# A change to a kernel

A Trainium2 kernel in raw Bass. Each change is traced through the code before it is run; then its result is given, and at the end why.

## The inputs

From the reference program:

~~~python
kernel_name = 'mk_early_fusion_d1_tok_img1024_r4_e8c935'
~~~

The reference program's inputs, by name, type and shape:

~~~text
x: float32 [32, 3, 64, 64]
txt: float32 [32, 32, 256]
L0_tok_ln1_w: float32 [768]
L0_tok_W: float32 [256, 768]
L0_tok_ln2_w: float32 [256]
L0_attn_Wq: float32 [256, 256]
L0_attn_bq: float32 [256]
L0_attn_Wk: float32 [256, 256]
L0_attn_bk: float32 [256]
L0_attn_Wv: float32 [256, 256]
L0_attn_bv: float32 [256]
L0_attn_Wo: float32 [256, 256]
L0_attn_bo: float32 [256]
L0_attn_Wks: float32 [256]
L0_attn_bks: float32 []
L0_ffn_shared_w1: float32 [256, 1024]
L0_ffn_shared_b1: float32 [1024]
L0_ffn_shared_w2: float32 [1024, 256]
L0_ffn_shared_b2: float32 [256]
L0_ffn_router_w: float32 [256, 8]
L0_ffn_router_b: float32 [8]
L0_ffn_exp_w1: float32 [8, 256, 1024]
L0_ffn_exp_b1: float32 [8, 1024]
L0_ffn_exp_w2: float32 [8, 1024, 256]
L0_ffn_exp_b2: float32 [8, 256]
~~~

## The kernel

This version passes the check below. Parts that the changes do not touch are left out, as marked.

~~~python
from contextlib import ExitStack
import numpy as np
import concourse.bass as bass
from concourse import mybir
F32 = mybir.dt.float32
BF16 = mybir.dt.bfloat16
F32R = mybir.dt.float32r
I32 = mybir.dt.int32
U32 = mybir.dt.uint32
ALU = mybir.AluOpType
ACT = mybir.ActivationFunctionType
AX = mybir.AxisListType
P = 128
# ... lines 14 to 18 left out
D = 256
KD = D // P
# ... lines 21 to 23 left out
FF = 1024
KF = FF // P
EXPERTS, TOP = 8, 2
EPS = 1e-5
TOKENS = IMAGES * SEQ
TILES = TOKENS // P
ROUNDS = 4
R_IMG = IMAGES // ROUNDS
R_TOK = R_IMG * SEQ
R_TILES = R_TOK // P
UNITS = 8
SLOT_TILES = TOP * TOKENS // P + EXPERTS - 1
ALL_TILES = TILES + SLOT_TILES
FIRST = TILES // 2
SORTED = FIRST + SLOT_TILES
ORDERS = EXPERTS + 2
RING = 2
W1_AT, W2_AT = 0, KD * FF
SPLIT = W2_AT + KF * D
# ... lines 43 to 49 stand in the diff
        self.engine, self.sem, self.n, self.base = engine, sem, 0, 0
    def ends(self, ins):
        ins.then_inc(self.sem, 1)
        self.n += 1
        return self
    def settled(self):
        self.engine.wait_ge(self.sem, self.base + self.n)
    def loop(self, i, first, per_round):
        self.base, self.n = first + i * per_round, 0
    def leave(self, first, per_round, rounds):
        assert self.n == per_round, (self.n, per_round)
        self.base, self.n = 0, first + per_round * rounds
def program(nc, a, out):
    ctx = ExitStack()
    with ctx:
        def sb(name, shape, dt=F32):
            return ctx.enter_context(nc.sbuf_tensor(name, shape, dt))
# ... lines 67 to 70 left out
        own = dram("own", [TOKENS, D])
        rows = dram("rows", [SLOT_TILES * P, D])
        ys = dram("ys", [SLOT_TILES * P, D])
        ps = ctx.enter_context(nc.psum_tensor("ps", [P, 8, 512], F32))
# ... lines 75 to 78 left out
        tri = sb("tri", [P, P], BF16)
        ones = sb("ones", [P, P], BF16)
        small = sb("small", [P, 64])
# ... lines 82 to 117 left out
        g_idf = sb("g_idf", [P, R_TILES, TOP])
        pick = sb("pick", [P, TOP, TILES, EXPERTS])
        gate = sb("gate", [P, TILES, TOP])
        cnt = sb("cnt", [P, TILES, EXPERTS], BF16)
        n_e = sb("n_e", [P, EXPERTS])
        n_cmp = sb("n_cmp", [P, EXPERTS, TILES])
        n_til = sb("n_til", [P, EXPERTS])
        one8 = sb("one8", [P, EXPERTS])
        end = sb("end", [P, EXPERTS])
        base = sb("base", [P, EXPERTS])
        where = sb("where", [P, TILES, EXPERTS])
        wsel = sb("wsel", [P, TILES, EXPERTS])
        slot_f = sb("slot_f", [P, TOP, TILES])
        slot_i = sb("slot_i", [P, TOP, TILES], I32)
        t_cmp = sb("t_cmp", [1, SLOT_TILES, EXPERTS - 1])
        order_f = sb("order_f", [1, ALL_TILES])
        at_f = sb("at_f", [1, ALL_TILES])
        need = sb("need", [1, ALL_TILES], I32)
        at = sb("at", [1, ALL_TILES], I32)
        t_alt = sb("t_alt", [1, SLOT_TILES, EXPERTS - 1])
        free_f = sb("free_f", [1, EXPERTS])
        free_i = sb("free_i", [1, 2, EXPERTS], I32)
        with ExitStack() as early:
            def sb_early(name, shape):
                return early.enter_context(nc.sbuf_tensor(name, shape, F32))
            px = sb_early("px", [P, ROUNDS, PD])
# ... lines 144 to 149 stand in the diff
                return middle.enter_context(nc.sbuf_tensor(name, shape, F32))
            qx = sb_middle("qx", [P, 2, KD, R_IMG, 2, SEQ])
            k_t = sb_middle("k_t", [P, 2, KD, R_TOK])
            v = sb_middle("v", [P, 2, R_IMG // 2, D])
        hp = sb("hp", [P, FF])
        hg = sb("hg", [P, FF])
        h_hi = sb("h_hi", [P, KF, P], F32R)
# ... lines 157 to 163 stand in the diff
        S = {n: sem(n) for n in (
            "c0_loaded", "c_loaded", "px0_loaded", "px_loaded", "tw_loaded", "tri_loaded", "w_loaded", "txt_loaded", "raw1_loaded", "raw2_loaded",
            "b1_0", "b1_1", "b2_0", "b2_1", "w_hi", "w_lo", "pad_set",
            "zeroed", "zero_set", "ones_set", "vec", "pool", "ve_tok", "rstd_tok", "ve_tail", "rstd_tail",
            "w_put", "pn_ready", "pn_tr", "pn_put", "tok_mm", "tok_taken", "tok_done",
            "ve_ready", "rstd_ready", "xn_ready", "xn_tr", "xn_put", "proj", "q_put", "k_put", "v_mm", "v_put",
            "scores", "logits", "shifted", "expd", "recip", "probs", "pr_tr", "pt_put", "av", "o_put",
            "wo_mm", "hb_ready", "h_new", "xf_ready", "xf_kept", "xf_tr", "xf_put", "rt_mm", "rt_read", "rt_lg", "rt_exp",
            "xf_stored", "rank_mm", "cnt_ready", "slots_ready", "scattered", "w1_ready", "w2_ready",
            "xs_loaded", "x_tr", "x_high", "x_put", "l1", "hp_ready", "gelu", "h_tr", "ht_hi", "ht_put", "l2", "y_ready",
# ... lines 174 to 176 left out
        SIDE_BANK = {"T": (6, 7, 6), "W": (7, 6, 7), "Q": (6, 7), "X": (6, 7, 6), "R": (7,), "K": (6, 7), "V": (6, 7)}
        def xn_puts(i, n):
            return KD * ((R_TILES + 1) * i + (n + 1 if n else 0))
        COMBINED = [j for b in range(FIRST) for j in (b, FIRST + b)]
        block = ctx.enter_context(nc.Block())
        C_LOADS = 8
        def weights_of(o):
            if o in (0, ORDERS - 1):
# ... lines 185 to 193 left out
        def _(sp):
            sp.dma_start(px[:, 0], a["patches"][0:P, :]).then_inc(S["px0_loaded"], 16)
            sp.dma_start(tw_t[:], a["tok_w"].rearrange("(k p) d -> p k d", p=P)).then_inc(S["tw_loaded"], 16)
            for i in range(1, ROUNDS):
                sp.dma_start(px[:, i], a["patches"][P * i:P * (i + 1), :]).then_inc(S["px_loaded"], 16)
            for n, name in enumerate(("wq", "wk", "wv", "wo")):
                sp.dma_start(w_t[:, n], a[name].rearrange("(k p) d -> p k d", p=P)).then_inc(S["w_loaded"], 16)
            for i in range(ROUNDS):
                sp.dma_start(h[:, R_TILES * i + 1:R_TILES * i + 3, :],
                             a["txt"].rearrange("b s d -> (b s) d")[2 * P * i:2 * P * (i + 1)]
# ... lines 204 to 214 stand in the diff
            def load(t, table, row, first=False):
                if not first:
                    sp.wait_ge(S["x_tr"], t)
                sp.dma_start(xs[:], table[bass.ds(row, 1)].rearrange("o p d -> (o p) d")).then_inc(S["xs_loaded"], 16)
# ... lines 219 to 226 stand in the diff
                load(FIRST + n, rows_t, n)
# ... lines 228 to 233 stand in the diff
            for n in range(4, FIRST):
                load(SORTED + n, own_t, FIRST + n)
            for n, j in enumerate(COMBINED):
                sp.wait_ge(S["combined"], n + 1)
                sp.dma_start(tile_rows(out, j), h[:, j, :]).then_inc(S["out_stored"], 16)
            sp.wait_ge(S["out_stored"], 16 * TILES)
        @block.gpsimd
        def _(pool):
# ... lines 242 to 244 left out
            g.memset(one8[:], 1.0).then_inc(S["ones_set"], 1)
            g.memset(pr[:], 0.0).then_inc(S["pool"], 1)
            g.memset(xn_t[:, :, :, SEQ:], 0.0).then_inc(S["ones_set"], 1)
            g.memset(order_f[:], 0.0).then_inc(S["ones_set"], 1)
            g.memset(at_f[:], 0.0).then_inc(S["ones_set"], 1)
            W_DST = ((raw[:, W1_AT:W2_AT].rearrange("p (k f) -> p k f", k=KD), S["raw1_loaded"]),
                     (raw[:, W2_AT:SPLIT].rearrange("p (k d) -> p k d", k=KF), S["raw2_loaded"]))
            def load_raw(o, layer):
                dst, loaded = W_DST[layer]
                g.dma_start(dst, weights_of(o)[layer].rearrange("(k p) c -> p k c", p=P)).then_inc(loaded, 16)
            def load_bias(o, layer):
                dst, loaded = ((b1s, b1_loaded), (b2s, b2_loaded))[layer]
                g.dma_start(dst[:, o % RING, :], weights_of(o)[2 + layer].partition_broadcast(P))\
                    .then_inc(loaded[o % RING], 16)
# ... lines 259 to 261 left out
            def high_part(dst, piece):
                g.tensor_scalar(dst(0), piece, 1.0, 0.0, ALU.mult, ALU.add).then_inc(S["w_hi"], 1)
            def low_part(dst, piece, n):
                pool.wait_ge(S["w_hi"], n + 1)
                g.tensor_tensor(dst(SPLIT), piece, dst(0).bitcast(F32), ALU.subtract).then_inc(S["w_lo"], 1)
            PIECES = SPLIT // PIECE
            def split_layer(o, layer):
                pool.wait_ge(W_DST[layer][1], 16 * (o + 1))
# ... lines 270 to 273 left out
                pool.wait_ge(S["w_lo"], PIECES * o + PIECES // 2 * (layer + 1))
            def tell_weights(o, layer):
                pool.wait_ge((b1_loaded, b2_loaded)[layer][o % RING], 16 * (o // RING + 1))
                pool.sem_inc((S["w1_ready"], S["w2_ready"])[layer], 1)
            def inverse_root(n, k, ready="ve_ready", done="rstd_ready", first=0):
                pool.wait_ge(S[ready], k)
                g.tensor_tensor(rstd[:, first:n], ve[:, first:n], half[:, first:n], ALU.pow).then_inc(S[done], 1)
# ... lines 281 to 294 left out
            def head_bias(i):
                pool.wait_ge(S["xn_ready"], R_TILES * (i + 1))
                for n in range(R_TILES):
                    h_n = h[:, R_TILES * i + n, :]
                    g.tensor_tensor(h_n, h_n, bo[:], ALU.add).then_inc(S["hb_ready"], 1)
            def multiply(n):
# ... lines 301 to 304 left out
                g.tensor_tensor(pr[:, n % 2, :, 0:SEQ], lg[:, n % 2],
                                rs[:, n % 2].unsqueeze(2).broadcast_to([2 * SEQ, 8, SEQ]), ALU.mult)\
# ... lines 307 to 313 left out
            for i in range(ROUNDS):
                before, after = i > 0, i + 1 < ROUNDS
                dst, piece = split_piece(0, i)
                for u in range(UNITS):
# ... lines 318 to 322 left out
                    if u == 3:
                        if i == 0:
                            for layer in range(2):
                                pool.wait_ge(W_DST[layer][1], 16)
                        high_part(dst, piece)
                    if u == 4:
                        low_part(dst, piece, i)
                    if before and u == 5:
                        tail_root(i - 1)
# ... lines 332 to 344 stand in the diff
            pool.wait_ge(S["xf_kept"], TILES)
            for j in range(TILES):
                for c in range(TOP):
                    g.indirect_dma_start(rows, bass.IndirectOffsetOnAxis(slot_i[:, c, j:j + 1], 0),
                                         xf[:, j, :], None).then_inc(S["scattered"], 16)
            for o in range(1, ORDERS):
                for layer in range(2):
                    if o >= RING:
                        gone = (S["hp_ready"], S["y_ready"])[layer]
                        if o == RING:
                            pool.wait_ge(gone, (2 - layer) * FIRST)
                        else:
                            e_ = o - RING - 1
                            done = pool.value_load(free_i[0:1, 1 - layer, e_:e_ + 1], min_val=FIRST,
                                                   max_val=2 * ALL_TILES)
                            pool.wait_ge(gone, done)
                            g.tensor_tensor(pad[0:1, o:o + 1], half[0:1, 0:1], half[0:1, 1:2], ALU.add)\
                                .then_inc(S["pad_set"], 1)
                        load_bias(o, layer)
                    split_layer(o, layer)
                    tell_weights(o, layer)
                    if o + 1 < ORDERS:
                        load_raw(o + 1, layer)
            pool.wait_ge(S["y_stored"], 16 * SLOT_TILES)
# ... lines 369 to 376 left out
        def _(act):
# ... lines 378 to 387 left out
            act.dma_start(rows.rearrange("(t p) d -> p t d", p=P)[:],
                          xf_s[:, 0, :].unsqueeze(1).broadcast_to([P, SLOT_TILES, D])).then_inc(S["zeroed"], 16)
            act.wait_ge(S["pool"], 2)
            s.activation(pad[0:1, 0:1], half[0:1, 0:1], ACT.Exp).then_inc(S["pad_set"], 1)
            act.wait_ge(S["ones_set"], 4)
# ... lines 393 to 419 left out
            def ffn_input(i, n):
                act.wait_ge(S["xf_tr"], R_TILES * i + n + 1)
                s.copy(xf_t[:, n].rearrange("p k c -> p (k c)"), ps[:, SIDE_BANK["X"][n], 0:KD * P])\
                    .then_inc(S["xf_put"], 1)
            def router_exp(i):
                act.wait_ge(S["rt_lg"], i + 1)
                s.activation(g_exp[:], g_lg[:], ACT.Exp).then_inc(S["rt_exp"], 1)
# ... lines 427 to 430 left out
            for i in range(ROUNDS):
                before, after = i > 0, i + 1 < ROUNDS
                for u in range(UNITS):
                    put(UNITS * i + u - 2)
                    exps(UNITS * i + u)
                    if u == 1:
                        if i > 1:
                            router_exp(i - 2)
# ... lines 439 to 442 left out
                            xn_tile(i + 1, n)
                    if after and u in (6, 7):
                        keys(i + 1, u - 6)
                    if before and u == 7:
                        for n in range(R_TILES):
                            ffn_input(i - 1, n)
# ... lines 449 to 457 stand in the diff
            def h_evac(t):
                for n in range(2):
                    act.wait_ge(S["h_tr"], 2 * t + n + 1)
                    s.copy(h_hi[:, 4 * n:4 * n + 4].rearrange("p k c -> p (k c)"), ps[:, 2 + n, :])\
                        .then_inc(S["ht_hi"], 1)
            def gelu(t):
# ... lines 464 to 480 stand in the diff
                gelu(t)
            t = ALL_TILES - 1
            h_evac(t - 1)
            gelu(t)
            h_evac(t)
        @block.vector
        def _(dve):
            e = nc.vector
            ch = Chain(dve, S["vec"])
            def variance(parts, i, sources):
                for c, src in enumerate(sources):
                    ch.ends(e.bn_stats(bn[:, parts * i + c, :], src))
            def pixels(i):
                return [px[:, i, PD // 2 * c:PD // 2 * (c + 1)] for c in range(2)]
            def settle(first, last, parts):
                ch.settled()
                for i in range(first, last):
                    ch.ends(e.bn_aggr(mv[:, i, :], bn[:, parts * i:parts * (i + 1), :]))
                ch.settled()
                e.tensor_scalar(ve[:, first:last], mv[:, first:last, 1], EPS, None, ALU.add)\
                    .then_inc(S["ve_tok"], 1)
            def scale_patches(i):
                e.tensor_scalar(pn[:, i, :], px[:, i, :], mv[:, i, 0:1], rstd[:, i:i + 1], ALU.subtract, ALU.mult)\
# ... lines 504 to 545 left out
            def spread(i, signal):
# ... lines 547 to 553 left out
                e.tensor_scalar(ve[:, 0:R_TILES], mv[:, 0:R_TILES, 1], EPS, None, ALU.add).then_inc(S[signal], 1)
            def normalise(i, dst, signal):
                for n in range(R_TILES):
                    e.tensor_scalar(dst[:, n, :], h[:, R_TILES * i + n, :], mv[:, n, 0:1], rstd[:, n:n + 1],
                                    ALU.subtract, ALU.mult).then_inc(S[signal], 1)
# ... lines 559 to 568 left out
            def shift(n):
# ... lines 570 to 578 left out
                e.tensor_tensor(lg[:, b], lg[:, b], mx[:, b].unsqueeze(2).broadcast_to([2 * SEQ, 8, SEQ]),
                                ALU.subtract).then_inc(S["shifted"], 1)
# ... lines 581 to 588 left out
            def select(i, g):
                dve.wait_ge(S["av"], UNITS * i + 4 * g + 4)
                reach(dve, S["wo_mm"], R_TILES * i)
                for k in range(KD):
                    o2 = ps[:, 4:6, :].rearrange("p c (a x) -> p (c a) x", a=2)[:, :, 2 * SEQ * k:2 * SEQ * (k + 1)]\
                        .rearrange("p b (a q) -> p b a q", a=2)
                    odd = o_odd[:, k].rearrange("p (b q) -> p b q", b=4)
                    reach(dve, S["o_put"], 8 * i + 4 * g + 2 * k - 2)
                    ch.ends(e.tensor_scalar(odd, o2[:, :, 1, :],
                                            parity[:, 1:2], vcols[:, 10 + k:11 + k], ALU.mult, ALU.add))
                    ch.settled()
                    for dst, at_q, n_q in (
                            (o_t[:, k, 0, 4 * IMG_TOK * g:4 * IMG_TOK * (g + 1)], 0, IMG_TOK),
                            (o_t[:, k, 1 + g, :], IMG_TOK, TXT_TOK)):
                        e.scalar_tensor_tensor(
                            dst.rearrange("p (b q) -> p b q", b=4), o2[:, :, 0, at_q:at_q + n_q], parity[:, 0:1],
                            odd[:, :, at_q:at_q + n_q], ALU.mult, ALU.add).then_inc(S["o_put"], 1)
            def residual(i, n):
                dve.wait_ge(S["hb_ready"], R_TILES * (i + 1))
                dve.wait_ge(S["wo_mm"], R_TILES * i + n + 1)
                h_n = h[:, R_TILES * i + n, :]
                e.tensor_tensor(h_n, ps[:, SIDE_BANK["W"][n], 0:D], h_n, ALU.add).then_inc(S["h_new"], 1)
            def tail_spread(i):
                dve.wait_ge(S["h_new"], R_TILES * (i + 1))
                spread(i, "ve_tail")
            def tail_normalise(i):
                dve.wait_ge(S["zeroed"], 16)
                dve.wait_ge(S["rstd_tail"], i + 1)
                reach(dve, S["xf_kept"], R_TILES * i)
                normalise(i, xf_s, "xf_ready")
# ... lines 619 to 622 left out
            def router_logits(i):
                dve.wait_ge(S["rt_mm"], i + 1)
                e.tensor_tensor(g_lg[:], ps[:, SIDE_BANK["R"][0], 0:R_TILES * EXPERTS]
                                .rearrange("p (n e) -> p n e", e=EXPERTS),
                                rb[:].unsqueeze(1).broadcast_to(R8), ALU.add).then_inc(S["rt_read"], 1)
                dve.wait_ge(S["rt_read"], i + 1)
                step(e.reduce_max(g_red[:], g_lg[:], AX.X))
                e.tensor_tensor(g_lg[:], g_lg[:], g_red[:].unsqueeze(2).broadcast_to(R8), ALU.subtract)\
                    .then_inc(S["rt_lg"], 1)
            def choose(i):
                dve.wait_ge(S["rt_exp"], i + 1)
                step(e.reduce_sum(g_red[:], g_exp[:], AX.X))
                step(e.reciprocal(g_rec[:], g_red[:]))
                step(e.tensor_tensor(g_prob[:], g_exp[:], g_rec[:].unsqueeze(2).broadcast_to(R8), ALU.mult))
                for n in range(R_TILES):
                    ch.ends(e.max(g_max[:, n], g_prob[:, n]))
                ch.settled()
                for n in range(R_TILES):
                    ch.ends(e.max_index(g_idx[:, n], g_max[:, n], g_prob[:, n]))
                step(e.tensor_tensor(g_red[:], g_max[:, :, 0], g_max[:, :, 1], ALU.add))
                step(e.tensor_scalar(g_red[:], g_red[:], 1e-9, None, ALU.add))
                ch.ends(e.tensor_copy(g_idf[:], g_idx[:, :, 0:TOP]))
                step(e.reciprocal(g_rec[:], g_red[:]))
                ch.ends(e.tensor_tensor(gate[:, R_TILES * i:R_TILES * (i + 1), :], g_max[:, :, 0:TOP],
                                        g_rec[:].unsqueeze(2).broadcast_to([P, R_TILES, TOP]), ALU.mult))
                for c in range(TOP):
                    e.tensor_tensor(pick[:, c, R_TILES * i:R_TILES * (i + 1), :],
                                    small[:, 43:43 + EXPERTS].unsqueeze(1).broadcast_to(R8),
                                    g_idf[:, :, c:c + 1].broadcast_to(R8), ALU.is_equal).then_inc(S["cnt_ready"], 1)
                ch.settled()
                dve.wait_ge(S["cnt_ready"], TOP * (i + 1))
# ... lines 654 to 668 left out
            e.memset(ones[:], 1.0).then_inc(S["tok_done"], 1)
            queries(0, 1)
            for i in range(ROUNDS):
                before, after = i > 0, i + 1 < ROUNDS
                for u in range(UNITS):
                    if u == 6:
                        select(i, 0)
# ... lines 676 to 679 left out
                    if i > 1 and u == 0:
                        router_logits(i - 2)
                    if after and u == 1:
                        head_normalise(i + 1)
                    if i > 1 and u == 1:
                        choose(i - 2)
                    if before and u == 2:
                        select(i - 1, 1)
                    if before and u == 4:
                        residual(i - 1, 0)
                        residual(i - 1, 1)
                    if before and u == 5:
                        residual(i - 1, 2)
                        tail_spread(i - 1)
                    if after and u in (5, 6):
                        queries(i + 1, u - 5)
# ... lines 696 to 762 stand in the diff
                e.tensor_tensor(x_lo[:].rearrange("p k c -> p (k c)"), ps[:, 5, 0:KD * P],
                                x_hi[:].rearrange("p k c -> p (k c)").bitcast(F32), ALU.subtract)\
                    .then_inc(S["x_put"], 1)
            def bias1(t, started=True):
                s_ = slot_of(t)
                for n in range(2):
                    dve.wait_ge(S["l1"], 2 * t + n + 1)
                    if started:
                        dve.wait_ge(S["gelu"], 2 * t - 1 + n)
                    e.tensor_tensor(hp[:, 512 * n:512 * (n + 1)], ps[:, n, :],
                                    b1s[:, bass.ds(s_, 1), 512 * n:512 * (n + 1)]
                                    .rearrange("p o f -> p (o f)"), ALU.add).then_inc(S["hp_ready"], 1)
            def h_evac(t):
                for n in range(2):
                    dve.wait_ge(S["ht_hi"], 2 * t + n + 1)
                    e.tensor_tensor(h_lo[:, 4 * n:4 * n + 4].rearrange("p k c -> p (k c)"), ps[:, 2 + n, :],
                                    h_hi[:, 4 * n:4 * n + 4].rearrange("p k c -> p (k c)").bitcast(F32),
                                    ALU.subtract).then_inc(S["ht_put"], 1)
            def bias2(t):
                s_ = slot_of(t)
                dve.wait_ge(S["l2"], t + 1)
                e.tensor_tensor(y[:], ps[:, 4, 0:D], b2s[:, bass.ds(s_, 1), :]
                                .rearrange("p o f -> p (o f)"), ALU.add).then_inc(S["y_ready"], 1)
            def shared_out(t, h_j):
                ch.settled()
                bias2(t)
                dve.wait_ge(S["y_ready"], t + 1)
                ch.ends(e.tensor_tensor(h_j, h_j, y[:], ALU.add))
            def sorted_out(t):
                dve.wait_ge(S["y_stored"], 16 * (t - FIRST))
                bias2(t)
            def combine(n):
                j = COMBINED[n]
                dve.wait_ge(yr_loaded[n % 2], 16 * TOP * (n // 2 + 1))
                ch.settled()
                ch.ends(e.scalar_tensor_tensor(h[:, j, :], yr[:, n % 2, 0, :], gate[:, j, 0:1], h[:, j, :],
                                               ALU.mult, ALU.add))
# ... lines 800 to 819 stand in the diff
            bias2(FIRST)
            h_evac(FIRST + 1)
            with dve.Fori(FIRST + 3, SORTED + 2) as t:
                bias1(t)
                x_evac(t + 1)
                sorted_out(t - 2)
                h_evac(t - 1)
            dve.wait_ge(S["y_stored"], 16 * SLOT_TILES)
            for t in range(SORTED + 2, ALL_TILES + 2):
                if t < ALL_TILES:
                    bias1(t)
                if t + 1 < ALL_TILES:
                    x_evac(t + 1)
                shared_out(t - 2, h[:, t - 2 - SLOT_TILES, :])
                if t - 1 < ALL_TILES:
                    h_evac(t - 1)
                if t > SORTED + 2:
                    for n in range(2):
                        combine(2 * (t - 3 - SORTED) + n)
            for n in range(2):
                combine(TILES - 2 + n)
        @block.tensor
        def _(pe):
            t_ = nc.tensor
# ... lines 844 to 893 left out
            def output(i, n):
                if n == 2:
                    pe.wait_ge(S["h_new"], R_TILES * i + 1)
                elif i + 2 < ROUNDS:
                    pe.wait_ge(S["xn_put"], xn_puts(i + 2, 2 + n))
                elif i + 1 < ROUNDS:
                    pe.wait_ge(S["v_put"], 2 * (i + 1) + 2)
                elif n == 0:
                    pe.wait_ge(S["rt_read"], i)
                else:
                    pe.wait_ge(S["xf_put"], R_TILES * i)
                pe.wait_ge(S["o_put"], 8 * (i + 1))
                for k in range(KD):
                    last = t_.matmul(ps[:, SIDE_BANK["W"][n], 0:D], o_t[:, k, n, :], w_t[:, 3, k, :],
                                     start=k == 0, stop=k == KD - 1)
                last.then_inc(S["wo_mm"], 1)
            def transpose_xf(i, n):
                if i + 2 < ROUNDS and n < 2:
                    pe.wait_ge(S["k_put"], 2 * (i + 2) + n + 1)
                elif n == 2:
                    pe.wait_ge(S["xf_put"], R_TILES * i + 1)
                pe.wait_ge(S["xf_ready"], R_TILES * i + n + 1)
                for k in range(KD):
                    last = t_.transpose(ps[:, SIDE_BANK["X"][n], P * k:P * (k + 1)], xf_s[:, n, P * k:P * (k + 1)],
                                        ident[:])
                last.then_inc(S["xf_tr"], 1)
            def route(i):
                pe.wait_ge(S["xf_put"], R_TILES * (i + 1))
                for n in range(R_TILES):
                    for k in range(KD):
                        last = t_.matmul(ps[:, SIDE_BANK["R"][0], 8 * n:8 * n + 8], xf_t[:, n, k, :], rw[:, k, :],
                                         start=k == 0, stop=k == KD - 1)
                last.then_inc(S["rt_mm"], 1)
# ... lines 927 to 980 left out
            for i in range(ROUNDS):
                before, after = i > 0, i + 1 < ROUNDS
                for u in range(UNITS):
# ... lines 984 to 1004 left out
                    if before and u == 3:
                        output(i - 1, 0)
                    if before and u == 4:
                        output(i - 1, 2)
# ... lines 1009 to 1012 left out
                if after:
                    scores(i + 1, 0)
                if before:
                    transpose_xf(i - 1, 1)
                    transpose_xf(i - 1, 2)
                    route(i - 1)
# ... lines 1019 to 1041 stand in the diff
                    pe.wait_ge(S["x_put"], t)
                for k in range(KD):
# ... lines 1044 to 1049 stand in the diff
                    w_hi, w_lo = w(k, 0), w(k, SPLIT)
                    for c, (x_part, w_part) in enumerate(((hi, w_lo), (lo, w_hi), (hi, w_hi))):
                        ins = t_.matmul(dst, x_part[:, k, :], w_part, start=(k, c) == (0, 0),
                                        stop=(k, c) == (chunks - 1, 2))
                return ins
# ... lines 1055 to 1071 stand in the diff
                        c = P * (4 * n + k)
                        last = t_.transpose(ps[:, 2 + n, P * k:P * (k + 1)], hg[:, c:c + P], ident[:])
                    last.then_inc(S["h_tr"], 1)
            def layer2(t):
                n_w = need_of(t)
# ... lines 1077 to 1093 stand in the diff
                    layer1(t, *now)
                    x_transpose(t + 1)
                    layer2(t - 2)
                    if c < 3:
                        now = need_of(t + 1), slot_of(t + 1)
                    h_transpose(t - 1)
            t = ALL_TILES - 1
            layer1(t, need_of(t), slot_of(t))
            layer2(t - 2)
            h_transpose(t - 1)
            layer2(t - 1)
            h_transpose(t)
            layer2(t)
# ... lines 1107 to 1110 left out
def constants():
# ... lines 1112 to 1114 left out
    bias = np.where(k < q, f(0), np.where(k == q, times, f(-1e30))).astype(f)
    odd = ((np.arange(P) // HS) % 2).astype(f)
    parity = np.stack([1 - odd, odd, (1 - odd) * f(HS ** -0.5), odd * f(HS ** -0.5)], 1).astype(f)
    small = np.zeros((P, 64), f)
# ... lines 1119 to 1154 left out
~~~

## The check

Each version is built for the chip and then run in the instruction-level simulator with its race detector on. The run must end, and the outputs must be finite and agree with the reference within bounds. A version can fail by a data race, a semaphore race, a deadlock, NaN or inf, wrong values, a read of memory that it has not written, or a refusal by the build. The simulator fills memory that was never written with NaN and refuses most reads of bytes that still belong to an earlier tile.

## Change 1, to the kernel above

~~~diff
--- before.py
+++ after.py
@@ -43,7 +43,7 @@
 PIECE = 1024
 KPAD = 64
 def reach(engine, sem, n):
-    if n > 0:
+    if not isinstance(n, int) or n > 0:
         engine.wait_ge(sem, n)
 class Chain:
     def __init__(self, engine, sem):
@@ -144,6 +144,7 @@
             pn = sb_early("pn", [P, ROUNDS, PD])
             pn_t = sb_early("pn_t", [P, ROUNDS, KP, P])
             tw_t = sb_early("tw_t", [P, KP, D])
+        xs = sb("xs", [P, D])
         raw = sb("raw", [P, SPLIT])
         with ExitStack() as middle:
             def sb_middle(name, shape):
@@ -157,7 +158,6 @@
         h_lo = sb("h_lo", [P, KF, P], F32R)
         x_hi = sb("x_hi", [P, KD, P], F32R)
         x_lo = sb("x_lo", [P, KD, P], F32R)
-        xs = sb("xs", [P, D])
         y = sb("y", [P, D])
         yr = sb("yr", [P, 2, TOP, D])
         sm_tri = xf_t[:, 0, 0, :]
@@ -204,11 +204,10 @@
                              .rearrange("(n p) d -> p n d", p=P)).then_inc(S["txt_loaded"], 16)
             sp.dma_start(sm_tri, a["c_tri"]).then_inc(S["tri_loaded"], 16)
             own_v = own.rearrange("(t p) d -> p t d", p=P)
-            for i in range(ROUNDS):
+            def store_round(i):
                 sp.wait_ge(S["xf_kept"], R_TILES * (i + 1))
                 sp.dma_start(own_v[:, R_TILES * i:R_TILES * (i + 1), :], xf[:, R_TILES * i:R_TILES * (i + 1), :])\
                     .then_inc(S["xf_stored"], 16)
-            sp.wait_ge(S["xf_stored"], 16 * ROUNDS)
             ys_v = ys.rearrange("(t p) d -> t p d", p=P)
             rows_t = rows.rearrange("(t p) d -> t p d", p=P)
             own_t = own.rearrange("(t p) d -> t p d", p=P)
@@ -219,8 +218,15 @@
             def store(n):
                 sp.wait_ge(S["y_ready"], FIRST + n + 1)
                 sp.dma_start(ys_v[bass.ds(n, 1)].rearrange("o p d -> (o p) d"), y[:]).then_inc(S["y_stored"], 16)
+            for i in range(ROUNDS // 2):
+                store_round(i)
+            sp.wait_ge(S["xf_stored"], 16 * (ROUNDS // 2))
             load(0, own_t, 0, first=True)
-            with sp.Fori(1, FIRST) as t:
+            store_round(ROUNDS - 2)
+            load(1, own_t, 1)
+            load(2, own_t, 2)
+            store_round(ROUNDS - 1)
+            with sp.Fori(3, FIRST) as t:
                 load(t, own_t, t)
             sp.wait_ge(S["scattered"], 16 * TOP * TILES)
             for n in range(4):
@@ -228,6 +234,7 @@
             with sp.Fori(4, SLOT_TILES) as n:
                 load(FIRST + n, rows_t, n)
                 store(n - 4)
+            sp.wait_ge(S["xf_stored"], 16 * ROUNDS)
             for n in range(4):
                 load(SORTED + n, own_t, FIRST + n)
                 store(SLOT_TILES - 4 + n)
@@ -332,13 +339,14 @@
                     if before and u == 7:
                         for n in range(R_TILES):
                             keep(i - 1, n)
+            pool.wait_ge(S["w_lo"], PIECES)
+            for layer in range(2):
+                tell_weights(0, layer)
             multiply(UNITS * ROUNDS - 1)
             tail_root(ROUNDS - 1)
             for n in range(R_TILES):
                 keep(ROUNDS - 1, n)
-            pool.wait_ge(S["w_lo"], PIECES)
             for layer in range(2):
-                tell_weights(0, layer)
                 load_raw(1, layer)
             pool.wait_ge(S["zeroed"], 16)
             pool.wait_ge(S["slots_ready"], 1)
@@ -449,9 +457,6 @@
             put(UNITS * ROUNDS - 2)
             router_exp(ROUNDS - 2)
             put(UNITS * ROUNDS - 1)
-            for n in range(R_TILES):
-                ffn_input(ROUNDS - 1, n)
-            router_exp(ROUNDS - 1)
             def x_evac(t):
                 act.wait_ge(S["x_tr"], t + 1)
                 s.copy(x_hi[:].rearrange("p k c -> p (k c)"), ps[:, 5, 0:KD * P]).then_inc(S["x_high"], 1)
@@ -464,17 +469,15 @@
                 for n in range(2):
                     act.wait_ge(S["hp_ready"], 2 * t + n + 1)
                     if n == 0:
-                        act.wait_ge(S["h_tr"], 2 * t)
-                    s.activation(hg[:, 512 * n:512 * (n + 1)], hp[:, 512 * n:512 * (n + 1)], ACT.Gelu)\
-                        .then_inc(S["gelu"], 1)
-            def gelu0():
-                for n in range(2):
-                    act.wait_ge(S["hp_ready"], n + 1)
+                        reach(act, S["h_tr"], 2 * t)
                     s.activation(hg[:, 512 * n:512 * (n + 1)], hp[:, 512 * n:512 * (n + 1)], ACT.Gelu)\
                         .then_inc(S["gelu"], 1)
             x_evac(0)
+            for n in range(R_TILES):
+                ffn_input(ROUNDS - 1, n)
             x_evac(1)
-            gelu0()
+            router_exp(ROUNDS - 1)
+            gelu(0)
             with act.Fori(1, ALL_TILES - 1) as t:
                 x_evac(t + 1)
                 h_evac(t - 1)
@@ -696,67 +699,65 @@
                     if before and u == 6:
                         tail_normalise(i - 1)
             denominators(UNITS * ROUNDS - 1)
-            last = ROUNDS - 1
-            router_logits(last - 1)
-            choose(last - 1)
-            select(last, 1)
-            for n in range(R_TILES):
-                residual(last, n)
-            tail_spread(last)
-            tail_normalise(last)
-            router_logits(last)
-            choose(last)
-            dve.wait_ge(S["cnt_ready"], TOP * ROUNDS)
-            e.tensor_tensor(cnt[:], pick[:, 0], pick[:, 1], ALU.add).then_inc(S["cnt_ready"], 1)
-            dve.wait_ge(S["rank_mm"], 1)
-            ch.ends(e.tensor_copy(n_e[:], ps[:, 7, 0:EXPERTS]))
-            ch.settled()
-            ch.ends(e.tensor_tensor(n_cmp[:], n_e[:].unsqueeze(2).broadcast_to([P, EXPERTS, TILES]),
-                                    small[:, 0:TILES].unsqueeze(1).broadcast_to([P, EXPERTS, TILES]), ALU.is_gt))
-            ch.settled()
-            ch.ends(e.reduce_sum(n_til[:], n_cmp[:], AX.X))
-            ch.settled()
-            ch.ends(e.tensor_scalar(n_til[:], n_til[:], 1.0, None, ALU.max))
-            ch.settled()
-            ch.ends(e.tensor_tensor_scan(end[:], one8[:], n_til[:], 0.0, ALU.mult, ALU.add))
-            ch.settled()
-            ch.ends(e.tensor_tensor(base[:], end[:], n_til[:], ALU.subtract))
-            ch.settled()
-            ch.ends(e.tensor_scalar(base[:], base[:], float(P), None, ALU.mult))
-            ch.settled()
-            ch.ends(e.tensor_tensor(where[:], ps[:, 6, 0:TILES * EXPERTS].rearrange("p (t e) -> p t e", e=EXPERTS),
-                                    base[:].unsqueeze(1).broadcast_to([P, TILES, EXPERTS]), ALU.add))
-            ch.settled()
-            for c in range(TOP):
-                ch.ends(e.tensor_tensor(wsel[:], where[:], pick[:, c], ALU.mult))
-                ch.settled()
-                ch.ends(e.reduce_sum(slot_f[:, c], wsel[:], AX.X))
-                ch.settled()
-            e.tensor_copy(slot_i[:], slot_f[:]).then_inc(S["slots_ready"], 1)
-            ch.ends(e.tensor_tensor(
-                t_cmp[:], small[0:1, 12:12 + SLOT_TILES].unsqueeze(2).broadcast_to([1, SLOT_TILES, EXPERTS - 1]),
-                end[0:1, 0:EXPERTS - 1].unsqueeze(1).broadcast_to([1, SLOT_TILES, EXPERTS - 1]), ALU.is_ge))
-            ch.settled()
-            dve.wait_ge(S["ones_set"], 4)
-            ch.ends(e.reduce_sum(order_f[:, FIRST:SORTED], t_cmp[:], AX.X))
-            ch.ends(e.tensor_tensor(t_alt[:], t_cmp[:], small[0:1, 51:50 + EXPERTS].unsqueeze(1)
-                                    .broadcast_to([1, SLOT_TILES, EXPERTS - 1]), ALU.mult))
-            ch.settled()
-            ch.ends(e.reduce_sum(at_f[:, FIRST:SORTED], t_alt[:], AX.X))
-            ch.settled()
-            ch.ends(e.tensor_scalar(at_f[:, FIRST:SORTED], at_f[:, FIRST:SORTED], -1.0, 1.0, ALU.mult, ALU.add))
-            ch.ends(e.tensor_scalar(order_f[:, FIRST:SORTED], order_f[:, FIRST:SORTED], 1.0, None, ALU.add))
-            ch.ends(e.tensor_scalar(order_f[:, SORTED:], order_f[:, SORTED:], float(ORDERS - 1), None, ALU.add))
-            ch.ends(e.tensor_scalar(at_f[:, SORTED:], at_f[:, SORTED:], float((ORDERS - 1) % RING), None, ALU.add))
-            ch.ends(e.tensor_scalar(free_f[:], end[0:1, :], float(FIRST), None, ALU.add))
-            ch.settled()
-            ch.ends(e.tensor_scalar(need[:], order_f[:], 1.0, None, ALU.add))
-            ch.ends(e.tensor_copy(at[:], at_f[:]))
-            ch.ends(e.tensor_scalar(free_i[:, 1, :], free_f[:], 2.0, None, ALU.mult))
-            ch.settled()
-            e.tensor_copy(free_i[:, 0, :], free_f[:]).then_inc(S["slots_ready"], 1)
-            dve.wait_ge(S["slots_ready"], 2)
+            router_logits(ROUNDS - 2)
+            choose(ROUNDS - 2)
+            select(ROUNDS - 1, 1)
+            def count():
+                dve.wait_ge(S["cnt_ready"], TOP * ROUNDS)
+                e.tensor_tensor(cnt[:], pick[:, 0], pick[:, 1], ALU.add).then_inc(S["cnt_ready"], 1)
+            def places():
+                dve.wait_ge(S["rank_mm"], 1)
+                ch.ends(e.tensor_copy(n_e[:], ps[:, 7, 0:EXPERTS]))
+                ch.settled()
+                ch.ends(e.tensor_tensor(n_cmp[:], n_e[:].unsqueeze(2).broadcast_to([P, EXPERTS, TILES]),
+                                        small[:, 0:TILES].unsqueeze(1).broadcast_to([P, EXPERTS, TILES]), ALU.is_gt))
+                ch.settled()
+                ch.ends(e.reduce_sum(n_til[:], n_cmp[:], AX.X))
+                ch.settled()
+                ch.ends(e.tensor_scalar(n_til[:], n_til[:], 1.0, None, ALU.max))
+                ch.settled()
+                ch.ends(e.tensor_tensor_scan(end[:], one8[:], n_til[:], 0.0, ALU.mult, ALU.add))
+                ch.settled()
+                ch.ends(e.tensor_tensor(base[:], end[:], n_til[:], ALU.subtract))
+                ch.settled()
+                ch.ends(e.tensor_scalar(base[:], base[:], float(P), None, ALU.mult))
+                ch.settled()
+                ch.ends(e.tensor_tensor(where[:], ps[:, 6, 0:TILES * EXPERTS].rearrange("p (t e) -> p t e", e=EXPERTS),
+                                        base[:].unsqueeze(1).broadcast_to([P, TILES, EXPERTS]), ALU.add))
+                ch.settled()
+                for c in range(TOP):
+                    ch.ends(e.tensor_tensor(wsel[:], where[:], pick[:, c], ALU.mult))
+                    ch.settled()
+                    ch.ends(e.reduce_sum(slot_f[:, c], wsel[:], AX.X))
+                    ch.settled()
+                e.tensor_copy(slot_i[:], slot_f[:]).then_inc(S["slots_ready"], 1)
+            def tables():
+                ch.ends(e.tensor_tensor(
+                    t_cmp[:], small[0:1, 12:12 + SLOT_TILES].unsqueeze(2).broadcast_to([1, SLOT_TILES, EXPERTS - 1]),
+                    end[0:1, 0:EXPERTS - 1].unsqueeze(1).broadcast_to([1, SLOT_TILES, EXPERTS - 1]), ALU.is_ge))
+                ch.settled()
+                dve.wait_ge(S["ones_set"], 4)
+                ch.ends(e.reduce_sum(order_f[:, FIRST:SORTED], t_cmp[:], AX.X))
+                ch.ends(e.tensor_tensor(t_alt[:], t_cmp[:], small[0:1, 51:50 + EXPERTS].unsqueeze(1)
+                                        .broadcast_to([1, SLOT_TILES, EXPERTS - 1]), ALU.mult))
+                ch.settled()
+                ch.ends(e.reduce_sum(at_f[:, FIRST:SORTED], t_alt[:], AX.X))
+                ch.settled()
+                ch.ends(e.tensor_scalar(at_f[:, FIRST:SORTED], at_f[:, FIRST:SORTED], -1.0, 1.0, ALU.mult, ALU.add))
+                ch.ends(e.tensor_scalar(order_f[:, FIRST:SORTED], order_f[:, FIRST:SORTED], 1.0, None, ALU.add))
+                ch.ends(e.tensor_scalar(order_f[:, SORTED:], order_f[:, SORTED:], float(ORDERS - 1), None, ALU.add))
+                ch.ends(e.tensor_scalar(at_f[:, SORTED:], at_f[:, SORTED:], float((ORDERS - 1) % RING), None, ALU.add))
+                ch.ends(e.tensor_scalar(free_f[:], end[0:1, :], float(FIRST), None, ALU.add))
+                ch.settled()
+                ch.ends(e.tensor_scalar(need[:], order_f[:], 1.0, None, ALU.add))
+                ch.ends(e.tensor_copy(at[:], at_f[:]))
+                ch.ends(e.tensor_scalar(free_i[:, 1, :], free_f[:], 2.0, None, ALU.mult))
+                ch.settled()
+                e.tensor_copy(free_i[:, 0, :], free_f[:]).then_inc(S["slots_ready"], 1)
+                dve.wait_ge(S["slots_ready"], 2)
             def slot_of(t):
+                if isinstance(t, int) and t < FIRST:
+                    return 0
                 return dve.value_load(at[0:1, bass.ds(t, 1)], min_val=0, max_val=RING - 1)
             def x_evac(t):
                 dve.wait_ge(S["x_high"], t + 1)
@@ -800,20 +801,34 @@
                 ch.settled()
                 e.scalar_tensor_tensor(h[:, j, :], yr[:, n % 2, 1, :], gate[:, j, 1:2], h[:, j, :],
                                        ALU.mult, ALU.add).then_inc(S["combined"], 1)
+            last = ROUNDS - 1
             x_evac(0)
+            for n in range(R_TILES):
+                residual(last, n)
+            tail_spread(last)
+            tail_normalise(last)
             bias1(0, started=False)
             x_evac(1)
+            router_logits(last)
+            choose(last)
+            count()
             bias1(1)
+            places()
             x_evac(2)
             h_evac(0)
+            bias1(2)
+            x_evac(3)
+            shared_out(0, h[:, 0, :])
+            h_evac(1)
+            tables()
             first = ch.n
-            with dve.Fori(2, FIRST + 2) as t:
-                ch.loop(t - 2, first, 1)
+            with dve.Fori(3, FIRST + 2) as t:
+                ch.loop(t - 3, first, 1)
                 bias1(t)
                 x_evac(t + 1)
                 shared_out(t - 2, tile_of(h, t - 2))
                 h_evac(t - 1)
-            ch.leave(first, 1, FIRST)
+            ch.leave(first, 1, FIRST - 1)
             bias1(FIRST + 2)
             x_evac(FIRST + 3)
             ch.settled()
@@ -1019,23 +1034,18 @@
             transpose_probs(UNITS * ROUNDS - 1)
             attend(UNITS * ROUNDS - 2)
             attend(UNITS * ROUNDS - 1)
-            for n in range(R_TILES):
-                output(ROUNDS - 1, n)
-            for n in range(R_TILES):
-                transpose_xf(ROUNDS - 1, n)
-            route(ROUNDS - 1)
-            pe.wait_ge(S["cnt_ready"], TOP * ROUNDS + 1)
-            pe.wait_ge(S["ones_set"], 3)
-            last = t_.matmul(ps[:, 6, 0:TILES * EXPERTS], tri[:], cnt[:].rearrange("p t e -> p (t e)"),
-                             start=True, stop=False)
-            for j in range(TILES - 1):
-                last = t_.matmul(ps[:, 6, EXPERTS * (j + 1):EXPERTS * TILES].rearrange("p (t e) -> p t e", e=EXPERTS),
-                                 ones[:], cnt[:, j:j + 1, :].broadcast_to([P, TILES - 1 - j, EXPERTS]),
-                                 start=False, stop=j == TILES - 2)
-            for j in range(TILES):
-                last = t_.matmul(ps[:, 7, 0:EXPERTS], ones[:], cnt[:, j, :], start=j == 0, stop=j == TILES - 1)
-            last.then_inc(S["rank_mm"], 1)
-            pe.wait_ge(S["slots_ready"], 2)
+            def rank():
+                pe.wait_ge(S["cnt_ready"], TOP * ROUNDS + 1)
+                pe.wait_ge(S["ones_set"], 3)
+                last = t_.matmul(ps[:, 6, 0:TILES * EXPERTS], tri[:], cnt[:].rearrange("p t e -> p (t e)"),
+                                 start=True, stop=False)
+                for j in range(TILES - 1):
+                    last = t_.matmul(ps[:, 6, EXPERTS * (j + 1):EXPERTS * TILES].rearrange("p (t e) -> p t e", e=EXPERTS),
+                                     ones[:], cnt[:, j:j + 1, :].broadcast_to([P, TILES - 1 - j, EXPERTS]),
+                                     start=False, stop=j == TILES - 2)
+                for j in range(TILES):
+                    last = t_.matmul(ps[:, 7, 0:EXPERTS], ones[:], cnt[:, j, :], start=j == 0, stop=j == TILES - 1)
+                last.then_inc(S["rank_mm"], 1)
             def x_transpose(t, first=False):
                 pe.wait_ge(S["xs_loaded"], 16 * (t + 1))
                 if not first:
@@ -1044,6 +1054,8 @@
                     last = t_.transpose(ps[:, 5, P * k:P * (k + 1)], xs[:, P * k:P * (k + 1)], ident[:])
                 last.then_inc(S["x_tr"], 1)
             def slot_of(t):
+                if isinstance(t, int) and t < FIRST:
+                    return 0
                 return pe.value_load(at[0:1, bass.ds(t, 1)], min_val=0, max_val=RING - 1)
             def in_parts(dst, hi, lo, w, chunks):
                 for k in range(chunks):
@@ -1055,17 +1067,19 @@
             def weights(s_, w_at, n):
                 return ring[:, bass.ds(s_, 1), w_at:w_at + n].rearrange("p o f -> p (o f)")
             def need_of(t):
+                if isinstance(t, int) and t < FIRST:
+                    return 1
                 return pe.value_load(need[0:1, bass.ds(t, 1)], min_val=1, max_val=ORDERS)
             def layer1(t, n_w, s_):
                 pe.wait_ge(S["w1_ready"], n_w)
                 pe.wait_ge(S["x_put"], t + 1)
-                pe.wait_ge(S["hp_ready"], 2 * t)
+                reach(pe, S["hp_ready"], 2 * t)
                 for n in range(2):
                     in_parts(ps[:, n, :], x_hi, x_lo,
                              lambda k, low: weights(s_, W1_AT + FF * k + 512 * n + low, 512), KD)\
                         .then_inc(S["l1"], 1)
             def h_transpose(t):
-                pe.wait_ge(S["ht_put"], 2 * t)
+                reach(pe, S["ht_put"], 2 * t)
                 for n in range(2):
                     pe.wait_ge(S["gelu"], 2 * t + n + 1)
                     for k in range(4):
@@ -1077,17 +1091,30 @@
                 s_ = slot_of(t)
                 pe.wait_ge(S["w2_ready"], n_w)
                 pe.wait_ge(S["ht_put"], 2 * t + 2)
-                pe.wait_ge(S["y_ready"], t)
+                reach(pe, S["y_ready"], t)
                 in_parts(ps[:, 4, 0:D], h_hi, h_lo, lambda k, low: weights(s_, W2_AT + D * k + low, D), KF)\
                     .then_inc(S["l2"], 1)
+            last = ROUNDS - 1
             x_transpose(0, first=True)
+            for n in range(R_TILES):
+                output(last, n)
             layer1(0, need_of(0), slot_of(0))
+            for n in range(R_TILES):
+                transpose_xf(last, n)
             x_transpose(1)
+            route(last)
             layer1(1, need_of(1), slot_of(1))
+            rank()
             x_transpose(2)
             h_transpose(0)
-            with pe.Fori(0, (ALL_TILES - 3) // 4) as turn:
-                first_t = 4 * turn + 2
+            for t in range(2, FIRST):
+                layer1(t, need_of(t), slot_of(t))
+                x_transpose(t + 1)
+                layer2(t - 2)
+                h_transpose(t - 1)
+            pe.wait_ge(S["slots_ready"], 2)
+            with pe.Fori(0, (ALL_TILES - 1 - FIRST) // 4) as turn:
+                first_t = 4 * turn + FIRST
                 now = need_of(first_t), slot_of(first_t)
                 for c in range(4):
                     t = first_t + c
~~~

### Trace

1. Hunks in the diff's order.
- `reach`: also waits when `n` is not an int.
- `xs` moves from after `x_lo` to before `raw`.
- SP: `store_round`; `xf_stored` waits become 32 early and 64 later; loads 0 to 2 unrolled; `Fori(3, FIRST)`.
- Pool: the `w_lo` wait and `tell_weights(0, layer)` move ahead of the last `multiply`.
- ACT: `x_evac(0)`, the last `ffn_input` and `router_exp`, and `gelu(0)` are interleaved; `gelu0` goes.
- DVE: `count`, `places` and `tables` become functions, placed among tiles 0 to 2; `slot_of` returns 0 for a Python t below FIRST; the loop starts at 3.
- PE: `rank` becomes a function; `need_of` and `slot_of` gain constants; the last `output`, `transpose_xf` and `route` go between the first expert tiles, with `x_transpose(0, first=True)` ahead of them; tiles 2 to FIRST-1 unrolled; the loop starts at FIRST. Banks 0 to 7 are touched.

2. Sizes. `SIDE_BANK["X"]` has three entries and `residual` runs n = 0, 1, 2, so R_TILES is 3, TILES = 12, FIRST = 6, SLOT_TILES = 24 + 7 = 31, SORTED = 37, ALL_TILES = 43. The PE loop gives (43 - 1 - 6) // 4 = 9 turns, t = 6 to 41, and t = 42 is the tail. The old loop gave 40 // 4 = 10 turns from 2, also ending at 41. Tile count agrees.

3. `reach`: with a loop expression as `n`, does it compare wrongly? `not isinstance(n, int)` short-circuits, and the wait is issued. For t = 0, `reach(pe, S["hp_ready"], 0)` issues nothing, which is right for a zero threshold.

4. `xs` in the early region. Who used those bytes? After `early` closes, `xs` takes the first 1024 bytes, where `px` stood. `load(0, own_t, 0, first=True)` follows `sp.wait_ge(S["xf_stored"], 32)`, behind `xf_kept` 6. That is the output of `tail_normalise(1)`, far downstream of the token stage that read `px`. `raw` and the middle buffers shift by 1 KiB; the gates on their first writes are in left-out lines. The total cannot be formed from what is printed, and the growth is at most 1 KiB.

5. SP order. Tiles 0 to 5 of `own` are rounds 0 and 1, and the wait at 32 needs both DMAs complete; round 2's store is issued only after it, so no other increment can fill the count. Loads of tiles 6 to 11 follow the wait at 64. `load(1)` waits `x_tr` 1, `load(2)` waits 2. Can `store_round(3)` block anything needed for its own `xf_kept` 12? `load(2)` is already issued, and xf_kept 12 needs only the tail of round 3, which wants x tiles 0 and 1 at most. It closes.

6. Pool. `w_lo` has four pieces, one per round (SPLIT = 2048 + 2048 = 4096, PIECE = 1024), all issued by u == 4 of round 3. The bias loads are DMAs whose issue is left out. `tell_weights(0, layer)` needs nothing from the last `multiply`, so no cycle appears.

7. Order across engines for the first tiles. PE: x_transpose 0, output, layer1 0, transpose_xf, x_transpose 1, route, layer1 1, rank. DVE: select(3, 1), x_evac 0, residuals, tail_normalise, bias1 0, x_evac 1, router_logits, choose, count, bias1 1, places. ACT: x_evac 0, ffn_input, x_evac 1, router_exp, gelu 0. `bias1(1)` waits `gelu` 1, reached after router_exp(3), whose `rt_lg` 4 is posted before. `rank` waits `cnt_ready` 9, posted before `bias1(1)`. No cycle is found.

8. Constants. `need_of` returns 1 and `slot_of` 0 for t below 6. Order 0 sets ready to 1 and lies in ring slot 0, and `order_f` and `at_f` were zeroed there, so `need` was 1 as well. In the loop, `need_of(first_t)` is read after `slots_ready` 2. DVE reads `at` after `tables`. `ch.loop(t - 3, first, 1)` and `leave(first, 1, FIRST - 1)`: trips t = 3 to 7 are 5, equal to FIRST - 1.

9. PSUM bank 5. The last attention results are consumed by `select(3, 1)`, which reads `ps[:, 4:6, :]` split by `a=2` into four blocks of 256 columns; for k = 0 and 1 it takes columns 0:96 and 96:192 of each block. So it reads bank 5 at columns 0:192 and 256:448. It begins after `dve.wait_ge(S["av"], UNITS * i + 4 * g + 4)` = 24 + 4 + 4 = 32, that is after `attend(31)`.

10. What PE does after `attend(31)`: the two defs up to `rank` issue nothing, then comes `x_transpose(0, first=True)`. Its body is `pe.wait_ge(S["xs_loaded"], 16)`, then, as `first` is true, no `x_put` wait, then transposes into `ps[:, 5, 0:128]` and `ps[:, 5, 128:256]`. Does anything there wait for `o_put` 32, which the last `select` posts? `pe.wait_ge(S["o_put"], 8 * (i + 1))` stands in `output`, one call later.

11. Could `xs_loaded` 16 carry that order indirectly? `load(0)` waits for `xf_stored` 32, from `xf_kept` 6, from the tail of round 1, which Pool keeps in round 2 at u == 7. All of that precedes `attend(31)`; no dependence on `select(3, 1)` exists. In the old code `x_transpose(0)` came after `output(3, n)` and `pe.wait_ge(S["slots_ready"], 2)`, so the order was carried by them; both now stand later on PE.

12. Timing makes it real. DVE, before `select(3, 1)`, still runs `denominators(31)`, `router_logits(2)` and the long `choose(2)`. The attention result in bank 5, columns 0:192, is overwritten by a TensorE write with no order against VectorE's read. The Trainium skill's PSUM page says two engines on one bank and quadrant at once collide, at disjoint columns too, and that the chip does not arbitrate.

13. Remaining places. Banks 0 and 1 for `layer1(0)` come after `output`'s `o_put` wait. `x_hi` and `x_lo` lie over the middle buffers; they are written after `x_tr` 1, which PE posts behind all `scores` and `attend`, and the skill's TensorE page gives matmuls in-order completion. Banks 6 and 7 in `rank` follow `cnt_ready` 9, behind the last router read.

14. Forecast: the SP, Pool and table changes close. The unordered write to bank 5 by `x_transpose(0, first=True)` against `select(3, 1)` holds on every schedule as a missing order; the race detector should report it before any output is compared.

Verdict before the run: it fails with a data race (chance of passing: 4 in 100).

### Result

The version failed with a data race.

~~~text
PsumBankConflict: PSUM bank conflict (core 0): DVE READ(ps) and the earlier PE WRITE(ps) both use PSUM bank 5, partitions 0-31, and nothing orders them: the earlier instruction is PE instruction #832 and engine DVE is only synchronized with PE instructions through #830.
Prior Instruction I-3799 :  PE Matmult out=[dt.float32@ps_set+2688:[[4096, 128], [1, 128]]] in=[dt.float32@ident_set:[[128, 128], [1, 128]], dt.float32@xs_set+128:[[256, 128], [1, 128]]] start_tensor_calc=True stop_tensor_calc=True is_transpose=True tile_size=(128, 128) tile_position=(0, 0)  update:S[x_tr]++1
Current Instruction I-2009 : DVE TensorScalarPtr wait:S[o_put]>=26 out=[dt.float32@o_odd_set:[[384, 128], [1, 192]]] in=[dt.float32@ps_set+2096:[[4096, 128], [256, 4], [1, 48]], dt.float32@parity_set+1:[[4, 128], [1, 1]], dt.float32@vcols_set+10:[[12, 128], [1, 1]]] op0=AluOpType.mult reverse0=False op1=AluOpType.add reverse1=False apply_transpose=False is_tensor_scalar_addr=False is_scalar_tensor_tensor=False is_tensor_tensor_scan=False negate_second_output=False  update:S[vec]++1
~~~

## Trying a fix

Steps 9 to 12 found it. `ps_set+2688` is bank 5, column 128: the k = 1 transpose of `x_transpose(0, first=True)`. `ps_set+2096` with `o_put` >= 26 is `select(3, 1)` at k = 0. The repair must make PE wait for `o_put` 32 first.

~~~diff
--- before.py
+++ after.py
@@ -1096,4 +1096,5 @@
                     .then_inc(S["l2"], 1)
             last = ROUNDS - 1
+            pe.wait_ge(S["o_put"], 8 * ROUNDS)
             x_transpose(0, first=True)
             for n in range(R_TILES):
~~~

Each `select` posts four `o_put`, so 32 covers both halves of all rounds; the `odd` reads are settled before those posts. `select(3, 1)` precedes DVE's `x_evac(0)` and needs nothing from the waiting transpose, so no cycle appears. `output(3, 0)` needs the same count. The moved `rank`, the reused buffers and left-out gates could still hide a second fault, but the printed order closes. Chance of passing: 87 in 100.

The patched version passed the check.

The run confirms that the patched version ends without a race, deadlock or wrong values in the simulator; it was not run on a chip. The patch cures the fault: the final `select` reads both banks up to its last increment, so 32 is the count needed. It gives up overlap of the first x transpose with `select(3, 1)`; `output(3, 0)` already waited for that count. The moves in left-out surroundings were not tested singly.

## Why change 1 failed

The deciding rule, from the Trainium skill's PSUM page and the message, is that two engines on one bank and quadrant must be ordered. Before the change, `output`'s `o_put` wait and the `slots_ready` wait stood ahead of this transpose on PE. On a chip (not run) the page gives `PSUM_COLLISION` on overlap, and an early transpose overwrites attention results in columns 0:192.

The trace in hindsight. The forecast was right, with the real cause; steps 9 to 12 decided it. Recounted and holding: 43 tiles, 9 PE loop turns, 5 DVE trips, four `w_lo` pieces, `o_put` 32.

One printed count is false: step 10's "the two defs up to `rank`". `rank` is the first of nine defs that stand between `attend(31)` and the call; none of them issues an instruction, so the step's conclusion holds.

Step 11's "All of that precedes `attend(31)`" is not proven by the printed lines; its conclusion needs only that no path from the last `select` leads to `xs_loaded`, and the message confirms that. Step 4 rests on left-out first writes of the shifted buffers; `attend`'s body is also unseen. The patched version's pass settles the remaining moves together, for the simulator. No second fault showed.

To carry over. When a call is moved ahead of other work on its queue, list the waits it used to inherit there and check that the other engines' earlier reads and writes of its PSUM bank and quadrant are still ordered before it.
